# A change to a kernel

A Trainium2 kernel in raw Bass. Each change is traced through the code before it is run; then its result is given, and at the end why.

## The inputs

From the reference program:

~~~python
kernel_name = 'mk_adj_resnorm_d4_adj_r2_a13b54'
~~~

The reference program's inputs, by name, type and shape:

~~~text
x: float32 [4096, 128]
adj: float32 [4096, 4096]
L0_gnn_t: float32 [1]
L0_gnn_alpha: float32 [1]
L0_gnn_W: float32 [128, 128]
L0_gnn_b: float32 [128]
L1_gnn_W_msg: float32 [128, 128]
L1_gnn_b_msg: float32 [128]
L1_gnn_W_ih: float32 [384, 128]
L1_gnn_W_hh: float32 [384, 128]
L1_gnn_b_ih: float32 [384]
L1_gnn_b_hh: float32 [384]
L2_gnn_weight: float32 [128, 128]
L2_gnn_att_src: float32 [1, 4, 32]
L2_gnn_att_dst: float32 [1, 4, 32]
L2_gnn_bias: float32 [128]
L3_gnn_W: float32 [128, 128]
L3_gnn_B: float32 [128]
L3_gnn_mu: float32 [1]
L3_gnn_sigma: float32 [1]
~~~

## The kernel

This version passes the check below. Parts that the changes do not touch are left out, as marked.

~~~python
import concourse.bass as bass
from concourse import mybir
from contextlib import ExitStack
P = 128
N = 4096
F = 128
NT = N // P
CH = 512
NCH = N // CH
TPC = CH // P
TPB = 4
NBLK = NT // TPB
BW = TPB * CH
RING = 4
HEADS = 4
FO = F // HEADS
# ... lines 17 to 26 left out
MASKED = 3
LATE = NT - TPC
HALF = 2
# ... lines 30 to 66 left out
def gnn_layers_kernel(nc, adjT, adj, x_nat, x_T, wpack, cpack, rpack, out):
# ... lines 68 to 71 left out
    with ctx:
# ... lines 73 to 86 left out
        kr = work[:, 0:KEPT * BW].rearrange("p (s w) -> p s w", s=KEPT)
        ky = work[:, KEPT * BW:].rearrange("p (s w) -> p s w", s=KEPT)
        s_dram = nc.dram_tensor("s_kept", (NCH * NS, P, BW), fp32).ap()
        v_dram = nc.dram_tensor("v_rows", (HEADS, N), fp32).ap()
        vnext = sb("vnext", [P, HEADS, CH])
        wp = sb("wp", [P, WEND])
        cp = sb("cp", [P, CEND])
        rp = sb("rp", [1, REND])
        bc = sb("bc", [P, REND])
        ident = sb("ident", [P, P])
        ones = sb("ones", [P, P])
        attd = sb("attd", [P, HEADS, P])
        atts = sb("atts", [P, 2 * HEADS])
        wd = sb("wd", [P, HEADS, P])
        ws = wp[:, W2N:W2N + 2 * HEADS]
        w2s = wp[:, W2T:W2T + F + 2 * HEADS]
        sc = sb("sc", [P, 8])
        oma, rmu, nk, br, bz, ksc, tinyc = (sc[:, i:i + 1] for i in range(7))
        sdg = sb("sdg", [P, NT])
        dtmp = sb("dtmp", [P, 3, NT])
        wn = sb("wn", [P, NT, HEADS])
        en = sb("en", [P, NT, HEADS])
        vm = sb("vm", [P, NT, HEADS])
        rows = sb("rows", [P, CH])
        agg = sb("agg", [P, CH])
        agg2 = sb("agg2", [P, CH])
        t0 = sb("t0", [P, CH])
        t1 = sb("t1", [P, CH])
        t2 = sb("t2", [P, CH])
        t3 = sb("t3", [P, CH])
        pre = sb("pre", [P, CH])
        stage = sb("stage", [P, CH])
        stageT = sb("stageT", [P, CH])
        st = sb("st", [P, TPC, 6])
        mv = sb("mv", [P, 4, TPC])
        msum = mv[:, 0, :]
        ve = sb("ve", [P, TPC])
        lg = sb("lg", [P, TPC])
        y0 = sb("y0", [P, TPC])
        n1 = sb("n1", [P, TPC])
        n2 = sb("n2", [P, TPC])
        rs = sb("rs", [P, TPC])
        nm = sb("nm", [P, TPC])
        dg = sb("dg", [P, 4, TPC])
        rden = sb("rden", [P, TPC * HEADS])
        a_sq = [rows, t2, t3, sb("a_sq", [P, CH])]
        low = t0
        wg = wp[:, 0:NT * FO]
        wg_h = t1
        neg_h = attd[:, :, :].rearrange("p h m -> p (h m)")
        sel_n = wp[:, W2N + 2 * HEADS:W2N + 2 * HEADS + 2 * FO]
        sel_d = wp[:, W2N + 2 * HEADS + 2 * FO:W2N + 4 * HEADS + 2 * FO]
        wgx = wd[:, 0:2, 0:len(EXTRA) * FO].rearrange("p s (x f) -> p s x f", f=FO)
        wd_h = sb("wd_h", [P, NT, 2])
        wd_z = sb("wd_z", [P, 2, 3])
        wd_s = sb("wd_s", [P, len(MOVED), 2, 3])
        wd_m = sb("wd_m", [P, NT, 3])
        wd_a = sb("wd_a", [P, NT, 3])
        dsum = sb("dsum", [P, TPC, HEADS])
        dv = pre[:, 0:TPC * 2 * FO].rearrange("p (t k) -> p t k", t=TPC)
        ps = ctx.enter_context(nc.psum_tensor("ps", [P, 8, CH], fp32))
        bank = [ps[:, i, :] for i in range(8)]
        rowacc = ps[:, 4:8, :].rearrange("p a q -> p (a q)")
        kr_e, ky_e = kr[:, KEPT - 1, :], ky[:, KEPT - 1, :]
        l0_mv = bank[2][:, 64:64 + 2 * TPC].rearrange("p (t k) -> p t k", t=TPC)
        l0_ve, l0_n2, l0_d = (bank[2][:, 80 + i * TPC:80 + (i + 1) * TPC] for i in range(3))
        l2_mv = bank[6][:, 0:2 * TPC].rearrange("p (t k) -> p t k", t=TPC)
        l2_ve, l2_n2 = (bank[6][:, 16 + i * TPC:16 + (i + 1) * TPC] for i in range(2))
        def tiles(ap):
            return ap.rearrange("p (t f) -> p t f", t=TPC)
        def by_head(ap):
            return ap.rearrange("p (a f) -> p a f", f=FO)
        def chunk(c):
            return bass.ds(c * CH, CH)
        def acc(c):
            return bank[7] if c % 2 else bank[0]
        def l0_acc(c):
            return bank[3] if c % 2 else bank[0]
        w0x = vnext[:, 0, 0:F]
        def with_logits(t0, t1, last):
# ... lines 167 to 173 stand in the diff
            return slice(i * CH // 2, (i + 1) * CH // 2)
# ... lines 175 to 187 stand in the diff
            return inv[:, FRESH[m % NF], :]
        s_wp, s_cp, s_rp, s_xt, s_xt_rest = (sem("in_" + n) for n in ("weights", "columns", "rows", "xT", "xT_rest"))
        x_parts = (0, N // 8, N // 4, N // 2, N)
        s_xa = [sem(f"in_x_{i}") for i in range(RING)]
        blk_in = [sem(f"block_in_{s}") for s in range(RING)]
        s_ident, s_ones, s_bc_ps, s_bc, s_att, s_wd_ps, s_wd, s_consts, s_dt, s_dy0, s_dy1, s_dsig, s_sdg = (
            sem(n) for n in ("ident", "ones", "rows_spread", "rows_kept", "att_masked", "wd_product", "wd_kept",
                             "consts", "diag_cut", "diag_seed", "diag_inverse", "diag_s", "diag_kept"))
        dve_order, act_order = sem("dve_order"), sem("act_order")
        l0_mult, l0_sum, l0_fold, l0_acc_taken, l0_deg, l0_proj, l0_var, l0_seed, l0_norm, l0_tr, \
            l0_xt_kept, l0_x_kept = (sem("l0_" + n) for n in (
                "block_multiplied", "block_summed", "rows_folded", "acc_taken", "degree", "projected",
                "variance", "rstd_seed", "normed", "transposed", "xT_kept", "x_kept"))
        kp_cut, kp_seed, kp_inv, kp_s = (sem("kept_" + n) for n in ("cut", "seed", "inverse", "s"))
        kp_out = [sem(f"kept_stored_{j}") for j in range(KEPT)]
        kp_in = [sem(f"kept_loaded_{j}") for j in range(NS)]
        l1_mult, l1_acc_taken, l1_msg_ps, l1_msg, l1_rz, l1_n_ps, l1_gates, l1_npre, l1_n, l1_pre, l1_pre_tr, l1_var, \
            l1_seed, l1_norm, l1_tr, l1_xt, l1_xt_kept, l1_x_kept, l1_g_ps, l1_exps, l1_g = (
                sem("l1_" + n) for n in (
                    "block_multiplied", "acc_taken", "message_product", "message", "rz_products", "n_products", "gates",
                    "n_argument", "n", "residual", "residual_transposed", "variance", "rstd_seed", "normed",
                    "transposed", "xT_staged", "xT_kept", "x_kept", "g_products", "exps", "g_kept"))
        l2_d, l2_vnext, l2_v, l2_tau, l2_sq_g, l2_low, l2_mult, l2_acc_taken, l2_tail_tr, l2_var, l2_seed, l2_rstd, \
            l2_norm, l2_tr, l2_xt, l2_x_kept, l2_h_ps, l2_h = (sem("l2_" + n) for n in (
                "d_spread", "v_next", "v_live", "tau", "squared_pool", "low_complete", "tile_multiplied",
                "acc_taken", "tail_transposed", "variance", "rstd_seed", "rstd", "normed", "transposed",
                "xT_staged", "x_kept", "h_product", "h_kept"))
        l2_den_read, l2_den_taken, l2_low_taken, l2_consts, l2_a_sq, l2_c_sq, l2_den_tr, l2_rden = (
            sem("l2_" + n) for n in ("denominators_read", "denominators_taken", "low_taken", "constants", "a_squared", "c_squared",
                                     "denominators_transposed", "denominators_inverted"))
        s_sel = sem("selections")
        l2_ready, l2_late = sem("l2_first_constants"), sem("l2_late_constants")
        l2_v_tr, l2_v_rows, l2_v_out, l2_v_in = (
            sem("l2_v_" + n) for n in ("transposed", "rows_kept", "stored", "loaded"))
        s_w0x = sem("first_weight_scaled")
        l0_copied, l0_sum_g, l0_added, l0_half, l0_rstd = (
            sem("l0_" + n) for n in ("block_copied", "blocks_summed_pool", "pool_sum_added", "rows_half", "rstd"))
        e_cut, e_seed, e_inv, e_s, e_out = (sem("early_" + n) for n in ("cut", "seed", "inverse", "s", "stored"))
        l3_staged = sem("l3_block_staged")
        half_mult, half_taken, half_tr, half_var, half_seed, half_norm = (
            sem("l3_half_" + n) for n in ("multiplied", "taken", "transposed", "variance", "seed", "normalised"))
        l3_cut, l3_seed, l3_inv, l3_s, l3_mult, l3_acc_taken, l3_tr, l3_var, l3_rseed, l3_norm, l3_stored = (
            sem("l3_" + n) for n in ("cut", "seed", "inverse", "s", "block_multiplied", "acc_taken", "transposed",
                                     "variance", "rstd_seed", "normed", "stored"))
        def block_loaded(eng, layer, c, b):
            eng.wait_ge(blk_in[b % RING], 16 * (NBLK // RING * (layer * NCH + c) + b // RING + 1))
        block = ctx.enter_context(nc.Block())
        @block.sync
        def _(sp):
            def load(src, c, b):
                sp.dma_start(ring[:, b % RING, :, :].rearrange("p t q -> p (t q)"),
                             src[bass.ds(c * NBLK + b, 1)].rearrange("a p w -> (a p) w")).then_inc(blk_in[b % RING], 16)
            for b in range(RING):
                q = slice(x_parts[b], x_parts[b + 1])
                sp.dma_start(xa[:, q], x_nat[:, q]).then_inc(s_xa[b], 16)
                load(adjT, 0, b)
            sp.dma_start(wp[:, :], wpack).then_inc(s_wp, 16)
            def summed(c, b):
                if b in (2, 3, 5):
                    sp.wait_ge(l0_sum_g, 2 * c + (2 if b == 5 else 1))
                elif b == 0:
                    sp.wait_ge(l0_copied, c + 1)
                else:
                    sp.wait_ge(l0_sum, 4 * c + {1: 1, 4: 2, 6: 3, 7: 4}[b])
                if b == EARLY:
                    sp.wait_ge(e_cut, c + 1)
            for k in range(RING, NCH * NBLK + RING):
                sp.wait_ge(l0_mult, k - RING + 1)
                summed((k - RING) // NBLK, (k - RING) % NBLK)
                load(adjT, k // NBLK % NCH, k % NBLK)
                if k == RING + 1:
                    sp.dma_start(xt[:, 0:2 * CH], x_T[:, 0:2 * CH]).then_inc(s_xt, 16)
            def layer1(c, b):
                if b % 2:
                    sp.wait_ge(kp_cut, c * NBLK + (b - RING + 1))
                sp.wait_ge(l1_mult, c * NBLK + (b - RING + 1))
                load(adjT, c, b)
            for b in range(RING, NBLK):
                layer1(0, b)
            with sp.Fori(1, NCH) as c:
# ... lines 268 to 277 left out
            def load_v(c):
                sp.wait_ge(l2_v, c * HEADS)
                sp.dma_start(vnext[:, :, :], v_dram[:, chunk(c)].unsqueeze(0).broadcast_to([P, HEADS, CH]))\
# ... lines 281 to 332 left out
        def _(pool):
# ... lines 334 to 357 left out
            def l1_keep_x(c):
                pool.wait_ge(l1_norm, c + 1)
                nc.gpsimd.tensor_tensor(tiles(xa[:, chunk(c)]), tiles(stage[:, :]),
                                        bc[:, R_B2:R_B2 + F].unsqueeze(1).broadcast_to([P, TPC, F]), ALU.add)\
# ... lines 362 to 364 left out
            def square(c, first=False):
                for nt in range(NT):
# ... lines 367 to 373 left out
                    nc.gpsimd.tensor_tensor(tau2[:, nt % NTAU, 0:k, :], tau[:, nt % NTAU, 0:k, :],
                                            a.unsqueeze(1).broadcast_to([P, k, CH]), ALU.mult).then_inc(l2_sq_g, 1)
# ... lines 376 to 381 left out
        def _(pe):
# ... lines 383 to 448 left out
            def l2_spread(c, h, to):
                mm(to, wd[:, h, :], xt[:, chunk(c)], start=True, stop=True).then_inc(l2_d, 1)
            def l1_message(c):
                pe.wait_ge(l1_acc_taken, c + 1)
                mm(bank[3], wp[:, WMT:WMT + F], agg[:, :], start=True, stop=True).then_inc(l1_msg_ps, 1)
            def l1_products(c, first):
                if not first:
                    pe.wait_ge(l1_g, c)
                pe.wait_ge(l1_msg, c + 1)
                for g in range(2):
                    mm(bank[2 + g], wp[:, WIT + g * F:WIT + (g + 1) * F], t0[:, :], start=True, stop=False)
                    last = mm(bank[2 + g], wp[:, WHT + g * F:WHT + (g + 1) * F], xt[:, chunk(c)],
                              start=False, stop=True)
                last.then_inc(l1_rz, 1)
                mm(bank[4], wp[:, WIT + 2 * F:WIT + 3 * F], t0[:, :], start=True, stop=True)
                mm(bank[5], wp[:, WHT + 2 * F:WHT + 3 * F], xt[:, chunk(c)], start=True, stop=True)\
                    .then_inc(l1_n_ps, 1)
            def l1_transpose_residual(c):
                pe.wait_ge(l1_pre, c + 1)
                transpose(bank[6], pre, l1_pre_tr)
            def l1_transpose(c):
                pe.wait_ge(l1_norm, c + 1)
                transpose(bank[6], stage, l1_tr)
            def l1_attend(c):
                pe.wait_ge(l1_xt, c + 1)
                wide = F + 2 * HEADS
                to = (bank[6], bank[7]) if c == NCH - 1 else (bank[1], bank[2])
                for t in range(TPC):
                    last = mm(to[t // 2][:, t % 2 * wide:(t % 2 + 1) * wide],
                              xt[:, c * CH + t * P:c * CH + (t + 1) * P], w2s, start=True, stop=True)
                last.then_inc(l1_g_ps, 1)
            def l1_chunk(c, tail, first=False, first_tail=False):
                for b in range(NBLK):
                    if first and b == 0:
                        pe.wait_ge(l0_norm, NCH - 1)
                        pe.wait_ge(l0_acc_taken, NCH - 1)
                    if first and b == NBLK - 1:
                        pe.wait_ge(l0_norm, NCH)
                    block_loaded(pe, 1, c, b)
                    products(acc(c), xb, b, l1_mult)
                    if first and b == 0:
                        l0_project(NCH - 1)
                    if first and b == 1:
                        l0_degree(NCH - 1)
                    if first and b == 3:
                        l0_transpose(NCH - 1)
                    if tail and b == 0:
                        l1_message(c - 1)
                    if tail and b == 1:
                        l1_products(c - 1, first_tail)
                    if tail and b == 3:
                        l1_transpose_residual(c - 1)
                    if tail and b == 6:
                        l1_transpose(c - 1)
                if tail:
                    l1_attend(c - 1)
            l1_chunk(0, tail=False, first=True)
            pe.wait_ge(l0_xt_kept, NCH)
            l1_chunk(1, tail=True, first_tail=True)
            for c in range(2, NCH):
                l1_chunk(c, tail=True)
            l1_message(NCH - 1)
            l1_products(NCH - 1, False)
            pe.wait_ge(l1_npre, NCH)
            pe.wait_ge(l1_xt, 1)
            for h in range(2):
                l2_spread(0, h, bank[4 + h])
            l1_transpose_residual(NCH - 1)
            for h in range(2):
                pe.wait_ge(l2_vnext, h + 1)
                l2_spread(0, 2 + h, bank[4 + h])
            l1_transpose(NCH - 1)
            l1_attend(NCH - 1)
            def l2_transpose_v():
                pe.wait_ge(l1_exps, 3 * NCH)
                for h in range(HEADS):
                    last = mm(bank[6][h * NT:(h + 1) * NT, 0:P], vm[:, :, h], ident[:, :], start=True, stop=True)
                last.then_inc(l2_v_tr, 1)
            def l2_tail_low(c):
                if c > 0:
# ... lines 529 to 535 stand in the diff
                    last = mm(bank[6][:, at + 2 * FO:at + 2 * FO + 2 * HEADS], agg2[:, q], sel_d,
                              start=True, stop=True)
# ... lines 538 to 543 stand in the diff
                transpose(bank[6], stage, l2_tr)
            def l2_project(c):
                pe.wait_ge(l2_xt, c + 1)
                for t in range(TPC):
                    last = mm(bank[6][:, t * P:(t + 1) * P], stageT[:, t * P:(t + 1) * P], wp[:, W3N:W3N + F],
                              start=True, stop=True)
                last.then_inc(l2_h_ps, 1)
            def l2_den(c, nt, tail):
                flags = dict(start=(nt == 0), stop=(nt == NT - 1))
                slot = nt % NTAU
                if tail and nt == 0:
                    pe.wait_ge(l2_den_taken, c)
                if not tail and nt == LATE:
                    pe.wait_ge(l2_late, 1)
                pe.wait_ge(l2_tau, (c * NT + (nt + 1)) * HEADS)
                for h in range(HALF):
                    if nt == 0:
                        mm(bank[5][h * FO:h * FO + 3, :], wd_z[:, h, :], tau[:, slot, h, :], **flags)
                    else:
                        mm(bank[5][h * FO:h * FO + 1, :], en[:, nt, h:h + 1], tau[:, slot, h, :], **flags)
                if nt in MOVED:
                    x = MOVED.index(nt)
                    mm(bank[5][0:3, :], wd_s[:, x, 0, :], tau[:, slot, HALF, :], **flags)
                    mm(bank[5][FO:FO + 3, :], wd_s[:, x, 1, :], tau[:, slot, MASKED, :], **flags)\
                        .then_inc(l2_den_read, 1)
                    return
                mm(bank[5][HALF * FO:HALF * FO + 2, :], wd_h[:, nt, :], tau[:, slot, HALF, :], **flags)
                mm(bank[5][MASKED * FO:MASKED * FO + 3, :], wd_m[:, nt, :], tau[:, slot, MASKED, :],
                   start=(nt == 0), stop=False).then_inc(l2_den_read, 1)
            def l2_low_sums(c, nt, tail):
                slot, a = nt % NTAU, ring[:, nt // TPB % RING, nt % TPB, :]
                g_m = gat[:, nt * P + MASKED * FO:nt * P + (MASKED + 1) * FO]
                flags = dict(start=(nt == 0), stop=(nt == NT - 1))
                if tail and nt == 0:
                    pe.wait_ge(l2_low_taken, c)
                elif nt == 0:
                    pe.wait_ge(l1_g, NCH)
                pe.wait_ge(l2_c_sq, c * masked_squares(NT - 1) + masked_squares(nt))
                mm(bank[7][0:FO, :], g_m, tau2[:, slot, MASKED, :], **flags)
                if nt % 2:
                    pe.wait_ge(l2_a_sq, c * NT + (nt + 1))
                    mm(bank[7][FO:2 * FO, :], g_m, a_sq[slot][:, :], **flags)
                    mm(bank[7][2 * FO:3 * FO, :], neg_h[:, nt // 2 * FO:(nt // 2 + 1) * FO], tau2[:, slot, HALF, :],
                       start=False, stop=(nt == NT - 1))
                else:
                    pe.wait_ge(l2_a_sq, c * NT + (nt + 2))
                    mm(bank[7][FO:2 * FO, :], g_m, a_sq[slot][:, :], **flags)
                    after = nt + 1
                    mm(bank[7][2 * FO:3 * FO, :], gat[:, after * P + HALF * FO:after * P + (HALF + 1) * FO],
                       a_sq[after % NTAU][:, :], start=(nt == 0), stop=False)
                if nt in EXTRA:
                    x = EXTRA.index(nt)
                    mm(bank[7][2 * FO:3 * FO, :], wgx[:, 1, x, :], tau2[:, slot, HALF, :], start=False, stop=False)
                    mm(bank[7][3 * FO:4 * FO, :], gat[:, nt * P + HALF * FO:nt * P + (HALF + 1) * FO],
                       a_sq[slot][:, :], start=(x == 0), stop=(x == len(EXTRA) - 1))
                last = mm(bank[5][MASKED * FO:MASKED * FO + 3, :], wd_a[:, nt, :], a, start=False, stop=(nt == NT - 1))
                if nt == NT - 1:
                    last.then_inc(l2_low, 1)
            def l2_num(c, nt, tail):
                flags = dict(start=(nt == 0), stop=(nt == NT - 1))
                slot = nt % NTAU
                if tail and nt == 0:
                    pe.wait_ge(l2_acc_taken, c)
                pe.wait_ge(l2_sq_g, c * NT + (nt + 1))
                for h in range(HEADS):
                    if h == MASKED:
                        g = wg[:, nt * FO:(nt + 1) * FO]
                    elif h == HALF and nt in EXTRA:
                        g = wgx[:, 0, EXTRA.index(nt), :]
                    elif h == HALF and half_masked(nt):
                        g = wg_h[:, nt // 2 * FO:(nt // 2 + 1) * FO]
                    else:
                        g = gat[:, nt * P + h * FO:nt * P + (h + 1) * FO]
                    last = mm(bank[4][h * FO:(h + 1) * FO, :], g, tau2[:, slot, h, :], **flags)
                last.then_inc(l2_mult, 1)
            def l2_chunk(c, tail):
                for nt in range(NT):
                    if tail and nt == 0:
                        l2_num(c - 1, NT - 1, tail)
                    l2_den(c, nt, tail)
# ... lines 624 to 703 left out
        def _(act):
# ... lines 705 to 817 left out
            def l1_candidate(c):
                act.wait_ge(l1_npre, c + 1)
# ... lines 820 to 827 left out
            def l1_exp(c):
# ... lines 829 to 836 left out
                if last:
                    fn(wd_m[:, LATE:NT, 0:1].rearrange("p (b t) k -> p b t k", b=2),
                       with_logits(F + MASKED, F + MASKED + 1, True), ACT.Exp, scale=0.2).then_inc(l1_exps, 1)
                    fn(wd_h[:, LATE + 1:NT:2, 0:1], with_logits(F + HALF, F + HALF + 1, True)[:, :, 1, :],
                       ACT.Exp, scale=0.2).then_inc(l1_exps, 1)
            def l2_late_constants():
                act.wait_ge(l1_g, NCH)
                act.wait_ge(l1_exps, 3 * NCH + 2)
                odd = gat[:, :].rearrange("p (t f) -> p t f", f=P)[:, LATE + 1:NT:2, HALF * FO:(HALF + 1) * FO]
                fn(wd_h[:, LATE:NT:2, 0:1], en[:, LATE:NT:2, HALF:HALF + 1], ACT.Copy)
                fn(wd_h[:, LATE + 1:NT:2, 1:2], en[:, LATE + 1:NT:2, HALF:HALF + 1], ACT.Copy, scale=-1.0)
                fn(wd_m[:, LATE:NT, 1:2], en[:, LATE:NT, MASKED:MASKED + 1], ACT.Copy, scale=-1.0)
                fn(wd_a[:, LATE:NT, 1:2], en[:, LATE:NT, MASKED:MASKED + 1], ACT.Copy)
                fn(wd_a[:, LATE + 1:NT:2, 2:3], en[:, LATE + 1:NT:2, HALF:HALF + 1], ACT.Copy)
                fn(neg_h.rearrange("p (t f) -> p t f", f=FO)[:, LATE // 2:, :], odd, ACT.Copy, scale=-1.0)\
# ... lines 852 to 918 left out
            def l2_take(c):
                act.wait_ge(l2_low, c + 1)
                fn(agg2[:, :], bank[5], ACT.Copy).then_inc(l2_den_taken, 1)
                fn(low[:, :], bank[7], ACT.Copy).then_inc(l2_low_taken, 1)
            def l2_take_numerators(c):
                act.wait_ge(l2_mult, (c + 1) * NT)
                fn(agg[:, :], bank[4], ACT.Copy).then_inc(l2_acc_taken, 1)
# ... lines 926 to 951 left out
            def l2_square_masked(c, nt, first):
# ... lines 953 to 956 left out
                fn(tau2[:, slot, MASKED, :], tau[:, slot, MASKED, :], ACT.Square).then_inc(l2_c_sq, 1)
# ... lines 958 to 1064 left out
        def _(dve):
# ... lines 1066 to 1207 left out
            def l1_argument(c):
# ... lines 1209 to 1212 left out
                v.tensor_tensor(agg2[:, :], pre[:, :], bank[4], ALU.add).then_inc(l1_npre, 1)
            def l1_residual(c):
                dve.wait_ge(l1_n, c + 1)
                dve.wait_ge(l1_npre, c + 1)
# ... lines 1217 to 1229 left out
            def l1_attend(c, final=False):
# ... lines 1231 to 1233 left out
                heads = with_logits(0, F, final).rearrange("p b t (h f) -> p b t h f", h=HEADS)
                for b in range(2):
                    last = v.tensor_tensor(g[:, b, :, :, :], heads[:, b, :, :, :],
                                           es[:, b, :, :].unsqueeze(3).broadcast_to([P, 2, HEADS, FO]), ALU.mult)
                if final:
                    for b in range(2):
                        t = LATE + 2 * b
                        v.tensor_tensor(wg.rearrange("p (t f) -> p t f", f=FO)[:, t:t + 2, :], heads[:, b, :, MASKED, :],
                                        wd_m[:, t:t + 2, 0:1].broadcast_to([P, 2, FO]), ALU.mult).then_inc(l2_consts, 1)
                        last = v.tensor_scalar(wg_h[:, t // 2 * FO:(t // 2 + 1) * FO], heads[:, b, 1, HALF, :],
# ... lines 1244 to 1288 left out
            then(v.tensor_tensor(sel_d[:, HEADS + HALF:HEADS + HALF + 1], ident[:, HALF * FO + 1:HALF * FO + 2],
                                 ident[:, MASKED * FO + 2:MASKED * FO + 3], ALU.add))
            step(v.tensor_tensor(sel_d[:, HEADS + HALF:HEADS + HALF + 1], sel_d[:, HEADS + HALF:HEADS + HALF + 1],
                                 ident[:, 2:3], ALU.add))
            v.tensor_tensor(sel_d[:, HEADS + MASKED:HEADS + MASKED + 1], ident[:, MASKED * FO + 1:MASKED * FO + 2],
# ... lines 1294 to 1309 left out
            def l2_invert(c):
# ... lines 1311 to 1314 left out
                v.tensor_tensor(dv[:, :, :].rearrange("p t (h f) -> p t h f", f=FO),
                                sums[:, :, 0:2 * FO].rearrange("p t (h f) -> p t h f", f=FO),
                                at[:, :, HALF:].unsqueeze(3).broadcast_to([P, TPC, 2, FO]), ALU.mult)\
# ... lines 1318 to 1331 left out
                shift().then_inc(l2_rstd, 1)
            def shift():
                then(v.scalar_tensor_tensor(out=l2_n2, in0=n1[:, :], scalar=-0.5, in1=l2_ve,
                                            op0=ALU.mult, op1=ALU.mult))
                then(v.scalar_tensor_tensor(out=rs[:, :], in0=l2_n2, scalar=1.5, in1=y0[:, :],
                                            op0=ALU.add, op1=ALU.mult))
                return v.scalar_tensor_tensor(out=nm[:, :], in0=l2_mv[:, :, 0], scalar=-1.0, in1=rs[:, :],
                                              op0=ALU.mult, op1=ALU.mult)
            def l2_combine(c):
                dve.wait_ge(l2_tail_tr, c + 1)
                dve.wait_ge(l2_rden, 2 * c + 2)
                masked = tiles(bank[6])[:, :, HALF * FO:]
                then(v.tensor_tensor(masked, masked, dv[:, :, :], ALU.add))
                then(v.tensor_tensor(by_head(bank[6]), by_head(bank[6]),
                                     rden[:, :].unsqueeze(2).broadcast_to([P, TPC * HEADS, FO]), ALU.mult))
                then(v.tensor_tensor(pre[:, :], bank[6], xa[:, chunk(c)], ALU.add))
                l2_variance()
            def l2_keep_h(c):
                dve.wait_ge(l2_h_ps, c + 1)
                v.tensor_tensor(tiles(xt[:, chunk(c)]), tiles(bank[6]),
                                bc[:, R_B3:R_B3 + F].unsqueeze(1).broadcast_to([P, TPC, F]), ALU.add)\
                    .then_inc(l2_h, 1)
            def l2_chunk(c, tail, first=False, begin=0, end=NT):
                for nt in range(begin, end):
                    if nt % TPB == 0:
                        block_loaded(dve, 2, c, nt // TPB)
                    free = not (first and nt < NTAU)
                    if free:
                        dve.wait_ge(l2_den_read, c * NT + (nt - NTAU + 1))
                        dve.wait_ge(l2_c_sq, c * masked_squares(NT - 1) + squares_before(nt - NTAU + 1))
                    a = ring[:, nt // TPB % RING, nt % TPB, :]
                    for i, h in enumerate(HEAD_ORDER):
                        if nt == 0:
                            dve.wait_ge(l2_v, c * HEADS + (i + 1))
                        if tail and nt == 12 and i == HEADS - 1:
                            o.settle()
                        if free and i == 1:
                            dve.wait_ge(l2_sq_g, c * NT + (nt - NTAU + 1))
                        v.scalar_tensor_tensor(out=tau[:, nt % NTAU, h, :], in0=bank[h], scalar=wn[:, nt, h:h + 1],
                                               in1=a, op1=ALU.mult,
                                               op0=ALU.is_lt if h == MASKED or h == HALF and half_masked(nt)
                                               else ALU.max).then_inc(l2_tau, 1)
                    if tail and nt == 6:
                        l2_invert(c - 1)
                    if tail and nt == 11:
                        l2_combine(c - 1)
                    if tail and nt == 12:
                        l2_aggregate()
                    if tail and nt == 15:
                        l2_scale(c - 1)
                    if tail and nt == 23:
                        l2_keep_h(c - 1)
            heads = gat[:, :].rearrange("p (t f) -> p t f", f=P)
            odd = heads[:, 1:LATE:2, HALF * FO:(HALF + 1) * FO]
            e_m, w_m = en[:, 0:LATE, MASKED:MASKED + 1], wn[:, 0:LATE, MASKED:MASKED + 1]
            e_h, w_h = en[:, 1:LATE:2, HALF:HALF + 1], wn[:, 1:LATE:2, HALF:HALF + 1]
            g_m, g_n, g_h = (x.rearrange("p (t f) -> p t f", f=FO) for x in (wg, neg_h, wg_h[:, :]))
            def l2_columns():
                for a, b, d in PLAIN:
                    v.memset(wd_h[:, a:b:d, 1:2], 0.0).then_inc(l2_consts, 1)
                    v.tensor_copy(wd_h[:, a:LATE:d, 0:1], en[:, a:LATE:d, HALF:HALF + 1]).then_inc(l2_consts, 1)
                    v.memset(wd_a[:, a:b:d, 2:3], 0.0).then_inc(l2_consts, 1)
                v.tensor_tensor(wd_h[:, 1:LATE:2, 0:1], e_h, w_h, ALU.mult).then_inc(l2_consts, 1)
                v.tensor_scalar(wd_h[:, 1:LATE:2, 1:2], e_h, -1.0, None, ALU.mult).then_inc(l2_consts, 1)
                v.tensor_tensor(wd_m[:, 0:LATE, 0:1], e_m, w_m, ALU.mult).then_inc(l2_consts, 1)
                v.tensor_scalar(wd_m[:, 0:LATE, 1:2], e_m, -1.0, None, ALU.mult).then_inc(l2_consts, 1)
                v.memset(wd_m[:, :, 2:3], 0.0).then_inc(l2_consts, 1)
                v.memset(wd_z[:, :, 1:3], 0.0).then_inc(l2_consts, 1)
                v.tensor_copy(wd_z[:, :, 0:1], en[:, 0, 0:HALF].unsqueeze(2)).then_inc(l2_consts, 1)
                x, d = MOVED[0], MOVED[1] - MOVED[0]
                e_s, w_s = en[:, x:MOVED[1] + 1:d, HALF:], wn[:, x:MOVED[1] + 1:d, HALF:]
                v.memset(wd_s[:, :, :, 0:1], 0.0).then_inc(l2_consts, 1)
                v.tensor_tensor(wd_s[:, :, :, 1], e_s, w_s, ALU.mult).then_inc(l2_consts, 1)
                v.tensor_scalar(wd_s[:, :, :, 2], e_s, -1.0, None, ALU.mult).then_inc(l2_consts, 1)
                v.memset(wd_a[:, :, 0:1], 0.0).then_inc(l2_consts, 1)
                v.tensor_copy(wd_a[:, 0:LATE, 1:2], e_m).then_inc(l2_consts, 1)
                v.tensor_copy(wd_a[:, 1:LATE:2, 2:3], e_h).then_inc(l2_consts, 1)
                x, d = EXTRA[0], EXTRA[1] - EXTRA[0]
                e_x, w_x = en[:, x:LATE:d, HALF:HALF + 1], wn[:, x:LATE:d, HALF:HALF + 1]
                v.tensor_tensor(wd_h[:, x:LATE:d, 0:1], e_x, w_x, ALU.mult).then_inc(l2_consts, 1)
# ... lines 1412 to 1424 stand in the diff
                v.memset(bank[5], 0.0).then_inc(l2_ready, 1)
            l1_attend(NCH - 2)
# ... lines 1427 to 1433 stand in the diff
            l2_weights()
            l2_chunk(0, tail=False, first=True, end=2)
            l1_attend(NCH - 1, final=True)
            l2_chunk(0, tail=False, first=True, begin=2)
            with dve.Fori(1, NCH) as c:
                o.enter(c, 1, PER_L2)
                l2_chunk(c, tail=True)
            o.leave(NCH - 1)
            def cut(m):
                dve.wait_ge(blk_in[m % RING], 16 * (3 * NCH * NBLK // RING + m // RING + 1))
                r = fresh(m)
                a = r
                if m == 0:
                    dve.wait_ge(l3_staged, 1)
                    a = ps[:, 0:TPB, :].rearrange("p t q -> p (t q)")
                v.scalar_tensor_tensor(out=r, in0=a, scalar=CUTOFF, in1=r, op0=ALU.is_lt, op1=ALU.mult)\
                    .then_inc(l3_cut, 1)
            def refine(m):
                r, y = fresh(m), sensed(m)
                dve.wait_ge(l3_seed, m + 1)
                then(v.tensor_tensor(r, r, y, ALU.mult))
                v.scalar_tensor_tensor(out=y, in0=r, scalar=2.0, in1=y, op0=ALU.subtract, op1=ALU.mult)\
                    .then_inc(l3_inv, 1)
            def l3_residual(c):
                dve.wait_ge(l3_tr, c + 1)
                for t in range(TPC):
                    q = slice(t * P, (t + 1) * P)
                    step(v.scalar_tensor_tensor(out=bank[7][:, q], in0=xt[:, c * CH + t * P:c * CH + (t + 1) * P],
                                                scalar=sdg[:, c * TPC + t:c * TPC + t + 1], in1=bank[7][:, q],
                                                op0=ALU.mult, op1=ALU.add))
                o.settle()
                dve.wait_ge(l2_x_kept, NCH)
                then(v.tensor_tensor(bank[7], bank[7], xb[:, c * CH:(c + 1) * CH], ALU.add))
                l2_variance(bank[7])
                o.settle()
                l2_aggregate(l3_var)
            def l3_finish(c):
                dve.wait_ge(l3_rseed, c + 1)
                then(shift())
                if c > 0:
                    dve.wait_ge(l3_stored, 16 * c)
                normalise(bank[7], l3_norm)
            cut(0)
            cut(1)
            cut(2)
            l2_invert(NCH - 1)
            refine(0)
            l2_combine(NCH - 1)
            o.settle()
            l2_aggregate()
            l2_scale(NCH - 1)
            refine(1)
            cut(3)
            refine(2)
            l2_keep_h(NCH - 1)
            cut(4)
            for m in range(3, NM):
                c, j = m // NF, m % NF
                refine(m)
                if m + 2 < NM:
                    cut(m + 2)
                if c > 0 and j == NF - 2:
                    l3_residual(c - 1)
                if c > 0 and j == NF - 1:
                    l3_finish(c - 1)
            def half_own():
                dve.wait_ge(l2_norm, NCH)
                for t in range(TPC):
                    q = slice((NCH - 1) * CH + t * P, (NCH - 1) * CH + (t + 1) * P)
                    at = (NCH - 1) * TPC + t
                    step(v.scalar_tensor_tensor(out=pre[:, t * P:(t + 1) * P], in0=xt[:, q], scalar=sdg[:, at:at + 1],
                                                in1=xb[:, q], op0=ALU.mult, op1=ALU.add))
            def half_residual(i):
                dve.wait_ge(half_tr, i + 1)
                o.settle()
                then(v.tensor_tensor(half_bank(i)[:, half(i)], half_bank(i)[:, half(i)], pre[:, half(i)], ALU.add))
                for t in range(i * TPC // 2, (i + 1) * TPC // 2):
                    step(v.bn_stats(st[:, t, :], half_bank(i)[:, t * P:(t + 1) * P]))
                o.settle()
                for t in range(i * TPC // 2, (i + 1) * TPC // 2):
# ... lines 1514 to 1569 left out
~~~

## The check

Each version is built for the chip and then run in the instruction-level simulator with its race detector on. The run must end, and the outputs must be finite and agree with the reference within bounds. A version can fail by a data race, a semaphore race, a deadlock, NaN or inf, wrong values, a read of memory that it has not written, or a refusal by the build. The simulator fills memory that was never written with NaN and refuses most reads of bytes that still belong to an earlier tile. The race detector takes semaphore waits and drains, with what follows from them, as order. Queue order serves between TensorE's matmuls and transposes, except in the row-tile case below; on another engine it does not order a compute instruction's write after an earlier compute instruction's read, whatever the distance. It also counts as data races, when nothing orders them, two engines on one PSUM bank and 32-partition quadrant, reads included; two matmuls from different row tiles of one tiling mode into one bank and quadrant; and two Pool instructions in which different Q7 cores both read or both write the same 16 partitions, the cores being counted from each operand's start partition. A wait on an engine's compute instruction covers its earlier compute instructions. Most reads of SBUF or PSUM bytes last written under another tensor's name are refused, padding included.

## Change 1, to the kernel above

~~~diff
--- before.py
+++ after.py
@@ -167,7 +167,7 @@
             pair = ps[:, 6:8, 0:2 * (F + 2 * HEADS)] if last else ps[:, 1:3, 0:2 * (F + 2 * HEADS)]
             return pair.rearrange("p b (t k) -> p b t k", t=2)[:, :, :, t0:t1]
         def sum_bank(c):
-            return bank[4 + c % 2]
+            return bank[5 - c % 2]
         def fresh(m):
             return ring[:, m % RING, :, :].rearrange("p t q -> p (t q)")
         def half(i):
@@ -175,13 +175,13 @@
         def half_of(i, columns):
             return columns[:, i * TPC // 2:(i + 1) * TPC // 2]
         def half_stats(i):
-            return bank[6 - 2 * i][:, 0:TPC].rearrange("p (t k) -> p t k", k=2)
+            return bank[6 - i][:, 0:TPC].rearrange("p (t k) -> p t k", k=2)
         def half_ve(i):
-            return bank[6 - 2 * i][:, 16:16 + TPC // 2]
+            return bank[6 - i][:, 16:16 + TPC // 2]
         def half_n2(i):
-            return bank[6 - 2 * i][:, 32:32 + TPC // 2]
+            return bank[6 - i][:, 32:32 + TPC // 2]
         def half_sum(i):
-            return bank[5 - 2 * i]
+            return bank[4 - i]
         def half_bank(i):
             return bank[7 * i]
         def sensed(m):
@@ -529,7 +529,7 @@
                     pe.wait_ge(l2_h, c)
                 else:
                     pe.wait_ge(l2_v_rows, 1)
-                pe.wait_ge(l2_acc_taken, c + 1)
+                pe.wait_ge(l2_low_taken, c + 1)
                 for t in range(TPC):
                     at, q = t * (2 * FO + 2 * HEADS), slice(t * P, (t + 1) * P)
                     mm(bank[6][:, at:at + 2 * FO], low[:, q], sel_n, start=True, stop=True)
@@ -538,6 +538,7 @@
                 last.then_inc(l2_den_tr, 1)
             def l2_tail_numerators(c):
                 pe.wait_ge(l2_rden, 2 * c + 2)
+                pe.wait_ge(l2_acc_taken, c + 1)
                 transpose(bank[6], agg, l2_tail_tr)
             def l2_transpose(c):
                 pe.wait_ge(l2_norm, c + 1)
@@ -1412,13 +1413,15 @@
                 v.tensor_scalar(wd_h[:, x:LATE:d, 1:2], e_x, -1.0, None, ALU.mult).then_inc(l2_consts, 1)
                 v.tensor_copy(wd_a[:, x:LATE:d, 2:3], e_x).then_inc(l2_consts, 1)
                 v.tensor_scalar(g_n[:, 0:LATE // 2, :], odd, -1.0, None, ALU.mult).then_inc(l2_consts, 1)
+            def l2_weights_masked():
+                v.tensor_tensor(g_m[:, 0:LATE, :], heads[:, 0:LATE, MASKED * FO:], w_m.broadcast_to([P, LATE, FO]),
+                                ALU.mult).then_inc(l2_consts, 1)
+            def l2_weights_half():
+                v.tensor_tensor(g_h[:, 0:LATE // 2, :], odd, w_h.broadcast_to([P, LATE // 2, FO]), ALU.mult)\
+                    .then_inc(l2_consts, 1)
             def l2_weights():
                 x, d = EXTRA[0], EXTRA[1] - EXTRA[0]
                 g_x, w_x = heads[:, x:LATE:d, HALF * FO:(HALF + 1) * FO], wn[:, x:LATE:d, HALF:HALF + 1]
-                v.tensor_tensor(g_m[:, 0:LATE, :], heads[:, 0:LATE, MASKED * FO:], w_m.broadcast_to([P, LATE, FO]),
-                                ALU.mult).then_inc(l2_consts, 1)
-                v.tensor_tensor(g_h[:, 0:LATE // 2, :], odd, w_h.broadcast_to([P, LATE // 2, FO]), ALU.mult)\
-                    .then_inc(l2_consts, 1)
                 v.tensor_tensor(wgx[:, 0, :, :], g_x, w_x.broadcast_to([P, len(EXTRA), FO]), ALU.mult)\
                     .then_inc(l2_consts, 1)
                 v.tensor_scalar(wgx[:, 1, :, :], g_x, -1.0, None, ALU.mult).then_inc(l2_consts, 1)
@@ -1427,7 +1430,10 @@
             kept_refine(NCH - 1, 3)
             l2_columns()
             l1_argument(NCH - 1)
+            dve.wait_ge(l1_npre, NCH)
+            l2_weights_half()
             l1_residual(NCH - 1)
+            l2_weights_masked()
             l1_variance(NCH - 1)
             l1_finish(NCH - 1)
             dve.wait_ge(l2_vnext, HEADS)
~~~

### Trace

1. The hunks, in order.
- `sum_bank(c)` changes from bank 4/5 to bank 5/4 for even/odd c.
- `half_stats`, `half_ve` and `half_n2` change from banks 6, 4 to banks 6, 5. `half_sum` changes from 5, 3 to 4, 3.
- `l2_tail_low` now waits on `l2_low_taken` at c+1 instead of `l2_acc_taken`. It reads `low` (t0) and `agg2` and writes bank 6.
- `l2_tail_numerators` gains `pe.wait_ge(l2_acc_taken, c + 1)` before transposing `agg` into bank 6.
- The writes of `wg` and `wg_h` leave `l2_weights` for two new functions. Each increments `l2_consts` once.
- DVE gains a wait on `l1_npre` at NCH. The half write then runs before `l1_residual(NCH - 1)` and the masked write just after it.

2. Bank arithmetic. NCH = 8, so the last chunk, 7, goes in halves. Before: sum_bank(5) = 5, sum_bank(6) = 4, half_sum = 5, 3 and half_stats = 6, 4. After: sum_bank(5) = 4, sum_bank(6) = 5, half_sum = 4, 3 and half_stats = 6, 5. This is exactly a swap of names 4 and 5. Half 0 still accumulates in chunk 5's bank, and half 1's statistics still sit in chunk 6's bank. Any wait that protected one of those reuses protects the same reuse now. The unprinted lines hold the users of `sum_bank`.

3. Does the swap break the entry from layer 2, where banks 4 and 5 have different owners? Bank 5 holds denominators and is read by `fn(agg2[:, :], bank[5], ACT.Copy).then_inc(l2_den_taken, 1)`. Bank 4 holds numerators and is read under `l2_acc_taken`. Chunk 0 of the last layer now opens bank 5. Its products need a refined block. On DVE, `refine(0)` stands after `l2_invert(NCH - 1)`, which reads what `l2_tail_low(NCH - 1)` produces. A PE product on block 0 placed before that tail could never start, so it comes after it in PE order. The tail waits for `l2_low_taken` at 8. The ACT copy of bank 5 is issued before the copy of bank 7, and a wait on an engine's compute instruction covers its earlier compute instructions. Bank 5 is therefore read out before chunk 0 writes it.

4. Chunk 1 opens bank 4. It needs `refine` of later blocks. `refine(1)` follows `l2_combine(NCH - 1)`, which waits `l2_tail_tr` at 8, and that transpose now sits behind `l2_acc_taken` at 8. The numerators have been copied out of bank 4 by then.

5. `l2_tail_low`, operands. Its matmuls read `low[:, q]` with `sel_n` and `agg2[:, q]` with `sel_d`. `low` is written under `l2_low_taken`, and `agg2` by the ACT instruction before it. At c = 0 the wait is for 1, at c = 3 for 4, at c = 7 for 8, one increment per chunk. `agg` is not read here. Bank 6 is still guarded by `l2_h` at c, or `l2_v_rows` at c = 0.

6. In layer 2, `agg` is read only in `transpose(bank[6], agg, l2_tail_tr)`, now behind its own wait. Can that wait hang? ACT needs `l2_mult` at (c+1)*32. The 32nd increment of chunk c comes from `l2_num(c - 1, NT - 1, tail)` in the next chunk's nt == 0, ahead of the tails. For the last chunk that call is not printed, but the old, earlier wait on the same value was already satisfied, so the later one is too.

7. Reverse direction: could ACT overwrite `agg`, `agg2` or `low` while the tail still reads? ACT's next copies wait `l2_low` at c+2 and `l2_mult` at (c+2)*NT. Both come from PE instructions issued long after the tails of chunk c, and TensorE matmuls complete in program order. Nothing depended on the dropped early wait. Bank 4's next start, `l2_num` at nt == 0, has its own `pe.wait_ge(l2_acc_taken, c)`.

8. The early `wg_h` write. `wg_h = t1`, and the write covers 14*32 = 448 of its 512 columns. Who still needs t1 from the last layer-1 chunk? `l1_argument` computes the n argument from gates, and its last printed instruction increments `l1_npre`. The new `dve.wait_ge(l1_npre, NCH)` covers that instruction and all DVE ones before it, so a read of a gate in t1 there has finished. Whether `l1_candidate` puts its result in t1, or `l1_residual` reads or scribbles on it, depends on omitted lines. No printed line shows such a use. PE uses t0 for the message, already a different buffer.

9. Inputs of that write. `odd` spans tiles 1 to 27 of `gat`, stored by `l1_attend(NCH - 2)` and earlier. `l2_columns` already reads the same `odd` for `g_n` and the same `w_h` for `wd_h`, before this point. Tiles 28 to 31 are left to the final attend. Shapes are [P, 14, 32] on each side, all in SBUF, which suits VectorE.

10. The early `wg` write covers wp columns 0 to 895, where layer-1 weights may live. `l1_message(7)` and `l1_products(7)` must have read them. The last product increments `l1_n_ps`. `l1_argument` reads bank 4, the result of the product just before it, and `l1_residual` waits both `l1_n` and `l1_npre` at 8. The explicit wait line of `l1_argument` is omitted, but its read of bank 4 requires it. A finished n product covers the message and gate products on PE.

11. `l1_attend(7)` on PE still reads `w2s` later, at W2T. Is W2T below 896? Before the change the same bytes were written once `l2_vnext` reached HEADS. On PE, only the transposes and `l1_attend(NCH - 1)` follow the last spread. DVE never waited on that attend before writing `wg`, so an overlap would already have been a race. Columns 896 to 1023 are written only in the final attend, unchanged.

12. Semaphore counts. `l2_consts` receives the same number of DVE increments in total, merely with two of them sooner. A consumer waiting for the total sees everything. A consumer of a partial total is not printed. The increments still come from one engine's ordered stream. Nothing is cleared.

13. Neighbours on DVE. The half write touches t1 between argument and residual, and the masked write touches wp between residual and variance. Neither shares bytes with `pre`, `st` or the PSUM statistics. `wgx` stays behind `l2_vnext`, as its storage `wd` requires, since `l2_spread` reads it.

14. Weighing. The riskiest access is the early write of `wg_h` into t1, closed by `dve.wait_ge(l1_npre, NCH)` as far as printed lines show. A hidden read of t1 in the residual would give a wrong result or a race. The bank swap is consistent, and the tail waits match their operands. The forecast is a pass.

Verdict before the run: it passes the check (chance of passing: 80 in 100).

### Result

The version passed the check.

## Why change 1 passed

A near version failed with a data race:

~~~text
PsumBankConflict: PSUM bank conflict (core 0): Activation READ(ps) and the earlier PE WRITE(ps) both use PSUM bank 4, partitions 0-31, and nothing orders them: the earlier instruction is PE instruction #4089 and engine Activation is only synchronized with PE instructions through #4079.
Prior Instruction I-6523 :  PE Matmult out=[dt.float32@ps_set+2048:[[4096, 128], [1, 512]]] in=[dt.float32@work_set+2560:[[16384, 128], [1, 512]], dt.float32@xt_set+640:[[4096, 128], [1, 128]]] start_tensor_calc=False stop_tensor_calc=False tile_size=(128, 128) tile_position=(0, 0) 
[cut]
~~~

From that version to this one:

~~~diff
--- before.py
+++ after.py
@@ -168,5 +168,5 @@
             return pair.rearrange("p b (t k) -> p b t k", t=2)[:, :, :, t0:t1]
         def sum_bank(c):
-            return bank[4 + c % 2]
+            return bank[5 - c % 2]
         def fresh(m):
             return ring[:, m % RING, :, :].rearrange("p t q -> p (t q)")
@@ -176,11 +176,11 @@
             return columns[:, i * TPC // 2:(i + 1) * TPC // 2]
         def half_stats(i):
-            return bank[6 - 2 * i][:, 0:TPC].rearrange("p (t k) -> p t k", k=2)
+            return bank[6 - i][:, 0:TPC].rearrange("p (t k) -> p t k", k=2)
         def half_ve(i):
-            return bank[6 - 2 * i][:, 16:16 + TPC // 2]
+            return bank[6 - i][:, 16:16 + TPC // 2]
         def half_n2(i):
-            return bank[6 - 2 * i][:, 32:32 + TPC // 2]
+            return bank[6 - i][:, 32:32 + TPC // 2]
         def half_sum(i):
-            return bank[5 - 2 * i]
+            return bank[4 - i]
         def half_bank(i):
             return bank[7 * i]
~~~

The riskiest point is the entry to the last layer. PE opens a sum bank there while ACT may still be copying layer 2's results. `l2_tail_low` now waits only for `l2_low_taken`. ACT issues `fn(agg2[:, :], bank[5], ACT.Copy)` before the copy that increments it, and a wait on an engine's compute instruction covers its earlier compute instructions, so bank 5 has been read out. The numerator copy `fn(agg[:, :], bank[4], ACT.Copy)` is not covered.

The near version kept `bank[4 + c % 2]`, so chunk 0 opened bank 4. Its message shows this: output offset 2048 is 4 × 512, bank 4. The right operand lies in `work`, offset 2560, inside `kr` slot 1, and `xt` offset 640 is tile 5: likely a kept block, which needs no refining on DVE. The ACT read is likely the `agg` copy. The gap from #4079 to #4089 fits eight tail matmuls and two products.

`return bank[5 - c % 2]` gives chunk 0 the bank already released. Bank 4 opens with chunk 1, after chunk 0's fresh blocks. `refine(1)` follows `l2_combine`, whose transpose waits `l2_acc_taken`. In the kernel before the change, the `l2_acc_taken` wait in `l2_tail_low` protected bank 4. The deciding rule, in the check and the message, is that two engines on one bank and quadrant need an order; the Trainium skill's PSUM page calls this a hardware error.

The trace in hindsight. The forecast was right. Step 3 decided it by pairing bank 5 with `l2_low_taken`, but part of its proof is false. It says "Its products need a refined block", and that a product before the tail "could never start". The near run's product read `work`, offset 2560, inside `kr`: a kept block, likely ready with no `refine`. The order comes from PE queue position after the tail's wait, not from `refine(0)`. Step 4's opening claim is unproven for the same reason, though its result holds through chunk 0's own fresh blocks. Step 7's "Nothing depended on the dropped early wait" is also false: with the old bank order, the last layer's opening of bank 4 after the last tail depended on it, as the near version's race shows. For that tail, bank 4's next start is not `l2_num`, and only the swap makes the dropped wait unnecessary there. Steps 8 and 10 rested on left-out lines about t1 and the layer-1 weights. The pass settles those doubts for the simulator.

To carry over. When a wait before a tail is replaced by an earlier one, list each PSUM bank that later matmuls on that queue open and check that the remaining wait, or another wait on that queue before the bank is opened, covers that bank's last reader. Check which memory the first operands come from before claiming that another engine's work holds them back.
